# A change to a kernel

A Trainium2 kernel in raw Bass. Each change is traced through the code before it is run; then its result is given, and at the end why.

## The inputs

From the reference program:

~~~python
kernel_name = 'mk_seq_postln_d1_jaxref_r8_5f2724'
_drawn_inputs = setup_inputs
def setup_inputs(seed: int=0):
    np.random.seed(seed)
    _w = jnp.asarray
    def _L0_attn_setup():
        import jax, jax.numpy as jnp
        import numpy as np
        D_MODEL = 128
        N_HEADS = 16
        HEAD_DIM = D_MODEL // N_HEADS
        key = jax.random.key(seed)
        ks = jax.random.split(key, 5)
        x = jax.random.normal(ks[0], (2, 256, D_MODEL), dtype=jnp.float32)
        s_in = 1.0 / np.sqrt(D_MODEL)
        qkv_w = jax.random.uniform(ks[1], (3 * D_MODEL, D_MODEL), jnp.float32, -s_in, s_in)
        qkv_b = jax.random.uniform(ks[2], (3 * D_MODEL,), jnp.float32, -s_in, s_in)
        out_w = jax.random.uniform(ks[3], (D_MODEL, D_MODEL), jnp.float32, -s_in, s_in)
        out_b = jax.random.uniform(ks[4], (D_MODEL,), jnp.float32, -s_in, s_in)
        return {'x': x, 'qkv_w': qkv_w, 'qkv_b': qkv_b, 'out_w': out_w, 'out_b': out_b}
    _L0_attn_in = _L0_attn_setup()
    def _L0_ffn_setup():
        import jax, jax.numpy as jnp
        import numpy as np
        E = 8
        TOPK = 2
        def _moe_forward(x, Wg, W1, W2, W3):
            B, S, D = x.shape
            xt = x.reshape(-1, D)
            T = xt.shape[0]
            logits = xt @ Wg.T
            scores = jax.nn.softmax(logits, axis=-1)
            w, idx = jax.lax.top_k(scores, TOPK)
            w = w / (w.sum(axis=-1, keepdims=True) + 1e-20)
            cw = jnp.zeros((T, E), xt.dtype).at[jnp.arange(T)[:, None], idx].add(w)
            h = jax.nn.silu(jnp.einsum('td,ehd->teh', xt, W1)) * jnp.einsum('td,ehd->teh', xt, W3)
            out = jnp.einsum('teh,edh->ted', h, W2)
            y = jnp.einsum('te,ted->td', cw, out)
            return y.reshape(B, S, D)
        key = jax.random.key(seed)
        k0, k1, k2, k3, k4 = jax.random.split(key, 5)
        B, S, D, H = (1, 256, 128, 352)
        scale = 0.02
        x = jax.random.normal(k0, (B, S, D), jnp.float32)
        Wg = jax.random.normal(k1, (E, D), jnp.float32) * scale
        W1 = jax.random.normal(k2, (E, H, D), jnp.float32) * scale
        W2 = jax.random.normal(k3, (E, D, H), jnp.float32) * scale
        W3 = jax.random.normal(k4, (E, H, D), jnp.float32) * scale
        return {'x': x, 'Wg': Wg, 'W1': W1, 'W2': W2, 'W3': W3}
    _L0_ffn_in = _L0_ffn_setup()
    _d = {'L0_attn_x': _L0_attn_in['x'], 'L0_attn_qkv_w': _L0_attn_in['qkv_w'], 'L0_attn_qkv_b': _L0_attn_in['qkv_b'], 'L0_attn_out_w': _L0_attn_in['out_w'], 'L0_attn_out_b': _L0_attn_in['out_b'], 'L0_ffn_Wg': _L0_ffn_in['Wg'], 'L0_ffn_W1': _L0_ffn_in['W1'], 'L0_ffn_W2': _L0_ffn_in['W2'], 'L0_ffn_W3': _L0_ffn_in['W3']}
    _x0 = _d['L0_attn_x']
    _d['L0_attn_x'] = jax.random.normal(jax.random.fold_in(jax.random.key(seed), 1), (32, 256, 128), dtype=_x0.dtype)
    del _x0
    return _d
def setup_inputs(seed=0):
    import zlib
    import numpy as np
    out = dict(_drawn_inputs(seed))
    spreads = {}
    factors = {'L0_ffn_Wg': 8.0, 'L0_ffn_W1': 8.0, 'L0_ffn_W2': 8.0, 'L0_ffn_W3': 8.0}
    for name, (base, spread) in spreads.items():
        noise = np.random.default_rng([zlib.crc32(name.encode()), seed]).standard_normal(out[name].shape)
        drawn = base * np.exp(spread * noise) if base else spread * noise
        out[name] = jnp.asarray(drawn.astype(out[name].dtype))
    for name, factor in factors.items():
        out[name] = (out[name] * factor).astype(out[name].dtype)
    return out
~~~

## The kernel

This version passes the check below. Parts that the changes do not touch are left out, as marked.

~~~python
import numpy as np
from contextlib import ExitStack
import concourse.bass as bass
from concourse import mybir
F32 = mybir.dt.float32
F32R = mybir.dt.float32r
BF16 = mybir.dt.bfloat16
I32 = mybir.dt.int32
ALU = mybir.AluOpType
ACT = mybir.ActivationFunctionType
AX = mybir.AxisListType
P = 128
D = 128
L = 256
BLOCKS = L // P
HEADS, HEAD_DIM = 16, 8
GROUP = 4
# ... lines 18 to 23 left out
EXPERTS, TOPK, HIDDEN = 8, 2, 352
TAKEN = -3.0e38
EPS = 1e-5
# ... lines 27 to 31 left out
        for s, rows in enumerate(parts.values()):
# ... lines 33 to 42 left out
    def ring(self, off, size=2):
        return ((self.b if self.b is not None else self.u) + off) % size
    def has(self, off):
        return self.b is None or 0 <= self.b + off < self.n
    def value(self, scale, plus):
        if (scale, plus) not in self.values:
            self.values[scale, plus] = self.eng.snap(self.base * scale + plus)
        return self.values[scale, plus]
    def index(self, off, scale=1):
        if self.b is not None:
            return (self.b + off) * scale
        return self.value(scale, (self.u + off) * scale)
    def wait(self, sem, off, per=1):
        if self.b is None or 0 <= self.b + off < self.n:
            self.eng.wait_ge(sem, self.index(off + 1, per))
            if self.alone:
                self.settle()
# ... lines 60 to 62 left out
    def wait_landed(self, sems, off, dmas=1):
# ... lines 64 to 71 left out
def visits(eng, n, body, unroll, lead, tail, ahead):
    first = -(-tail // unroll) * unroll
    count = max(0, (n - ahead - first) // unroll)
# ... lines 75 to 86 left out
TASKS = [
    [[("pack_k0", 1)], [("pack_k1", 1)], [("project", -2)]],
    [[("pack_q0", 1)], [("pack_q1", 1)], [("values", 1), ("heads0", -1)]],
    [[("heads1", -1)], [("split", 2)], [("centred", -2)]],
    [[("mixed", -1)], [], [("router", -2)]],
]
# ... lines 93 to 99 stand in the diff
    xt_v = xt.rearrange("d (b t) -> b d t", t=L)
    spent = kept["spent"]
    ctx = ExitStack()
    with ctx:
        def sb(name, shape, dt=F32):
            return ctx.enter_context(nc.sbuf_tensor(name, shape, dt))
        def sem(name):
            spent.append(nc.alloc_semaphore(name=name))
            return spent[-1]
        wqkv_sb = sb("wqkv_sb", [P, 3 * D])
        bqk_sb = sb("bqk_sb", [P, 2])
        bv_sb = sb("bv_sb", [P, D])
        wo_sb = sb("wo_sb", [P, D])
        bo_sb = sb("bo_sb", [P, BLOCKS * D])
        wg_sb = sb("wg_sb", [P, EXPERTS])
        sel_f = sb("sel_f", [P, GROUPS * 4 * P])
# ... lines 116 to 121 stand in the diff
        xt_sb = sb("xt_sb", [P, 2, L])
        xb = sb("xb", [P, BLOCKS * D])
        split = {k: sb(k, [P, L], F32R) for k in ("qh", "ql", "kh", "kl")}
# ... lines 125 to 135 left out
        heads = sb("heads", [P, BLOCKS, D])
        heads_t = sb("heads_t", [P, L])
        y = sb("y", [P, BLOCKS, D])
        stats = sb("stats", [P, BLOCKS, 6])
# ... lines 140 to 145 stand in the diff
        ps_m = ctx.enter_context(nc.psum_tensor("ps_m", [P, 2, 512], F32))
        loaded = sem("loaded")
        consts_ready = sem("consts_ready")
# ... lines 149 to 163 left out
        shift_taken = [sem(f"shift_taken{g}") for g in range(GROUPS)]
        taken = {t: sem(f"taken_{t}") for t, _ in ORDER}
        high_ready = sem("high_ready")
# ... lines 167 to 172 stand in the diff
        def shift_group(g):
            return (g - 1 + LAG) % GROUPS, (g - 1 + LAG) // GROUPS
        def two_before(sem_of, it, h, off):
# ... lines 176 to 180 left out
        S_BANK = [[(3 * g + k) % 2 for k in range(3)] for g in range(GROUPS)]
        N_CONST_LOADS = 8
        @block.sync
        def _(sp):
            for dst, src in ((wqkv_sb[:], wqkv), (bqk_sb[:], bqk), (bv_sb[:], bv), (wo_sb[:], wo), (bo_sb[:], bo),
                             (wg_sb[:], wg), (sel_f[:], sel), (cst[:], consts)):
                sp.dma_start(dst, src).then_inc(loaded, 16)
            def visit(it):
                def load_xt(off):
                    sp.dma_start(xt_sb[:, it.ring(off), :], xt_v[it.index(off)]).then_inc(xt_landed[it.ring(off)], 16)
# ... lines 191 to 267 left out
        def _(act):
            act.wait_ge(loaded, 16 * N_CONST_LOADS)
            def copy_out(it, task, off, dst, src, bias=None):
                it.wait(made[task], off)
                if bias is None:
                    act.activation(dst, src, ACT.Copy).then_inc(taken[task], 1)
                else:
                    act.activation(dst, src, ACT.Identity, bias=bias).then_inc(taken[task], 1)
            def task(it, name, off):
                p = it.ring(off)
                bank = ps_m[:, BANK_OF[name], :]
# ... lines 279 to 288 left out
                if name == "split":
# ... lines 290 to 292 left out
                    act.activation(split["kh"][:], bank[:, L:2 * L], ACT.Identity,
                                   bias=bqk_sb[:, 1:2]).then_inc(high_ready, 1)
                if name == "mixed":
                    it.wait(made["project"], off - 1)
                    copy_out(it, name, off, heads_t[:], bank[:, 0:L])
                if name == "centred":
# ... lines 299 to 306 stand in the diff
                act.activation(shift_t[:, h % 2, :], shift_columns(h), ACT.Copy).then_inc(shift_taken[h], 1)
            def visit(it):
                for g in range(GROUPS):
# ... lines 310 to 312 left out
                    if it.has(0):
                        it.wait(st_done[g], 0)
                        it.wait(pv_done[(g + 2) % GROUPS], 0 if g >= 2 else -1)
                        act.activation(probs[:, g % 2, :], ps_st[:].rearrange("p k f -> p (k f)"), ACT.Exp,
                                       scale=float(HEAD_DIM) ** -0.5).then_inc(exp_done[g], 1)
# ... lines 318 to 321 left out
                    if it.has(off):
# ... lines 323 to 325 left out
                        act.activation(out_t[:, p, h, :], ps_o[:, 0:L], ACT.Copy).then_inc(out_t_ready[h], 1)
# ... lines 327 to 331 left out
        def _(dve):
# ... lines 333 to 337 left out
            def task(it, name, off):
# ... lines 339 to 347 left out
                if name == "values":
# ... lines 349 to 357 left out
                    last.then_inc(taken[name], 1)
                if name in ("heads0", "heads1"):
# ... lines 360 to 366 left out
                    nc.vector.tensor_tensor(
                        heads[:, k, :].rearrange("p (h d) -> p h d", d=HEAD_DIM), v[:, :, 0:HEAD_DIM],
                        rsum[:, k, :].rearrange("p (h o) -> p h o", o=1).to_broadcast([P, HEADS, HEAD_DIM]),
                        ALU.mult).then_inc(taken[name], 1)
                if name == "project":
# ... lines 372 to 374 left out
                    nc.vector.tensor_tensor(y[:].rearrange("p k d -> p (k d)"), bank[:, 0:BLOCKS * D], xb[:],
                                            ALU.add).then_inc(taken[name], 1)
                    it.wait(taken[name], off)
                    for k in range(BLOCKS):
                        last = nc.vector.bn_stats(stats[:, k, :], y[:, k, :])
                    last.then_inc(stats_ready, 1)
                    it.wait(stats_ready, off)
                    it.settle()
# ... lines 383 to 399 stand in the diff
                        nc.vector.tensor_copy(shift[:, h % 2, 0, :, :], m).then_inc(shift_hi[h], 1)
                        it.wait(shift_hi[h], off)
                        nc.vector.tensor_tensor(shift[:, h % 2, 1, :, :], m, shift[:, h % 2, 0, :, :].bitcast(F32),
                                                ALU.subtract).then_inc(shift_ready[h], 1)
# ... lines 404 to 408 left out
        def _(pe):
            pe.wait_ge(loaded, 16 * N_CONST_LOADS)
            pe.wait_ge(consts_ready, 2 + GROUP)
            mm = nc.tensor.matmul
            def task(it, name, off):
                p = it.ring(off)
                bank = ps_m[:, BANK_OF[name], :]
                at = ORDER.index((name, off))
                if it.b is None:
                    before, boff = ORDER[(at - 2) % len(ORDER)]
                    it.wait(taken[before], boff if at >= 2 else boff - 1)
                else:
                    found = False
                    for back in range(2, 4 * len(ORDER), 2):
                        before, boff = ORDER[(at - back) % len(ORDER)]
                        boff += (at - back) // len(ORDER)
                        if not found and it.has(boff):
                            it.wait(taken[before], boff)
                            found = True
# ... lines 428 to 523 left out
            def visit(it):
                for g in range(GROUPS):
# ... lines 526 to 539 left out
                    if it.has(voff):
                        weighted(it, g, vh, voff)
# ... lines 542 to 603 stand in the diff
                sp.dma_start(raw[:], w).then_inc(landed, 16)
# ... lines 605 to 645 stand in the diff
            done = [0]
            def chain(instruction):
                done[0] += 1
# ... lines 649 to 684 stand in the diff
            chain(v.tensor_tensor(starts[:], ends[:], needed[:], ALU.subtract))
            chain(v.tensor_scalar(starts[:], starts[:], float(P), None, ALU.mult))
            for e in range(E):
# ... lines 688 to 708 stand in the diff
            chain(v.tensor_tensor(score[1][:], e_gap[:], score[0][:], ALU.mult))
            chain(v.tensor_tensor(den[:], score[0][:], score[1][:], ALU.add))
# ... lines 711 to 765 stand in the diff
    RING, IDX = 4, 8
    CHUNKS = [(c, min(P, HIDDEN - c)) for c in range(0, HIDDEN, P)]
    ctx = ExitStack()
    with ctx:
        def sb(name, shape, dt=F32):
            return ctx.enter_context(nc.sbuf_tensor(name, shape, dt))
        def sem(name):
            return ctx.enter_context(nc.semaphore(name))
# ... lines 774 to 789 left out
        gathered = [sem(f"gathered{i}") for i in range(RING)]
        scattered = [sem(f"scattered{i}") for i in range(RING)]
        block = ctx.enter_context(nc.Block())
        pace = dict(unroll=IDX, lead=4, tail=2, ahead=4)
        @block.gpsimd
        def _(pool):
            def visit(it):
                if it.has(3):
                    it.wait(idx_ready, 3)
                    it.wait(x_turned, 3 - RING)
                    pool.indirect_dma_start(
                        out=xg[:, it.ring(3, RING), :], out_offset=None, in_=x1_rows,
                        in_offset=bass.IndirectOffsetOnAxis(ap=idx[:, it.ring(3, IDX), 0:1], axis=0),
                    ).then_inc(gathered[it.ring(3, RING)], 16)
                if it.has(-2):
                    it.wait(y_taken, -2)
                    pool.indirect_dma_start(
                        out=out_rows, out_offset=bass.IndirectOffsetOnAxis(ap=idx[:, it.ring(-2, IDX), 1:2], axis=0),
                        in_=rows_out[:, it.ring(-2, RING), :], in_offset=None,
                    ).then_inc(scattered[it.ring(-2, RING)], 16)
# ... lines 810 to 814 left out
            def visit(it):
                if it.has(0):
                    it.wait(a_done, 0)
                    it.wait(h_ready, -2)
                    act.activation(act_a[:, it.ring(0), :], ps_a[:, it.ring(0), 0:HIDDEN], ACT.Silu).then_inc(a_taken, 1)
                if it.has(1):
                    it.wait(x_turned, 1)
                    it.wait(b_done, -1)
                    act.activation(x_high[:, it.ring(1), :], ps_x[:, 0:P], ACT.Copy).then_inc(high_taken, 1)
                if it.has(-2):
                    it.wait(y_done, -2)
                    it.wait_landed(scattered, -2 - RING)
                    act.activation(rows_out[:, it.ring(-2, RING), :], ps_y[:, 0:D], ACT.Copy).then_inc(y_taken, 1)
# ... lines 828 to 907 left out
def combine(nc, eps, kept, picked_rows, out):
    x1, weight = kept["y"], kept["weight"]
    tiles = x1.shape[1]
    C = 4
    BY_ACT = 1
    RING, LOADS = 4, 8
    AHEAD = 6
# ... lines 915 to 920 left out
    with ctx:
        def sb(name, shape, dt=F32):
            return ctx.enter_context(nc.sbuf_tensor(name, shape, dt))
        def sem(name):
            return ctx.enter_context(nc.semaphore(name))
        pick = sb("pick", [P, LOADS, TOPK, C, D])
# ... lines 927 to 931 left out
        deviation, scale, offset = (sb(k, [P, RING, C]) for k in ("deviation", "scale", "offset"))
        landed = [sem(f"landed{i}") for i in range(LOADS)]
        stored = [sem(f"stored{i}") for i in range(RING)]
        weighed_ready = [sem(f"weighed_ready{k}") for k in range(TOPK)]
# ... lines 936 to 940 left out
        pace = dict(unroll=LOADS, lead=AHEAD, tail=2, ahead=AHEAD)
        @block.sync
        def _(sp):
            def visit(it):
                if it.has(AHEAD):
                    it.wait(weighed_ready[TOPK - 1], AHEAD - LOADS)
                    for k in range(TOPK):
                        sp.dma_start(pick[:, it.ring(AHEAD, LOADS), k, :, :], picked[k][it.index(AHEAD)]).then_inc(
                            landed[it.ring(AHEAD, LOADS)], 16)
                if it.has(-1):
                    it.wait(act_normal, -1)
                    it.wait(dve_normal, -1)
                    sp.dma_start(out_v[it.index(-1)], normal[:, it.ring(-1, RING), :, :]).then_inc(
# ... lines 954 to 960 stand in the diff
                if it.has(3):
                    it.wait(weighed_ready[TOPK - 1], 3 - RING)
                    pool.tensor_copy(w_chunk[:, it.ring(3, RING), :, :],
                                     weight[:, :, bass.ds(it.index(3, C), C)]).then_inc(w_ready, 1)
                if it.has(1):
                    r = it.ring(1, RING)
                    it.wait(weighed_ready[0], 1)
                    it.wait(z_ready, 1 - RING)
                    pool.tensor_tensor(part[:, r, :, :].rearrange("p t d -> p (t d)"),
                                       weighed[:, r, 0, :, :].rearrange("p t d -> p (t d)"),
                                       x1_flat[:, bass.ds(it.index(1, C * D), C * D)], ALU.add).then_inc(part_ready, 1)
            visits(pool, n, visit, **pace)
        @block.scalar
        def _(act):
            def visit(it):
                if it.has(2):
                    r = it.ring(2, RING)
                    it.wait_landed(landed, 2, TOPK)
                    it.wait(w_ready, 2)
                    it.wait(z_ready, 2 - RING)
                    for k in range(TOPK):
                        for t in range(C):
                            last = act.activation(weighed[:, r, k, t, :], pick[:, it.ring(2, LOADS), k, t, :], ACT.Copy,
                                                  scale=w_chunk[:, r, k, t:t + 1])
                        last.then_inc(weighed_ready[k], 1)
                if it.has(0):
                    r = it.ring(0, RING)
                    it.wait(z_mv_ready, 0)
                    act.activation(deviation[:, r, :], z_mv[:, r, :, 1], ACT.Sqrt, bias=eps).then_inc(deviation_ready, 1)
# ... lines 990 to 999 left out
        def _(dve):
            v = nc.vector
            def visit(it):
# ... lines 1003 to 1026 left out
                if it.has(-1):
                    it.wait(offset_ready, -1)
                    it.wait_landed(stored, -1 - RING)
# ... lines 1030 to 1034 left out
def build(nc, x, xt, wqkv, bqk, bv, wo, bo, wg, sel, consts, w1, w3, w2, out):
    tokens = x.shape[0]
    tiles = tokens // P
    places = -(-(tiles * TOPK + EXPERTS - 1) // 8) * 8
# ... lines 1039 to 1041 left out
    with ctx:
        def sb(name, shape, dt=F32):
            return ctx.enter_context(nc.sbuf_tensor(name, shape, dt))
        cst = sb("cst", [P, consts.shape[1]])
        at = columns(tiles, places)
        def consts_at(name):
            return cst[:, at[name][0]:at[name][1]]
# ... lines 1049 to 1055 stand in the diff
        kept.update(w_high=[sb(f"w{k}_high", [P, EXPERTS * HIDDEN], F32R) for k in (1, 3)],
                    w_low=[sb(f"w{k}_low", [P, EXPERTS * HIDDEN], F32R) for k in (1, 3)],
                    w2=sb("w2_sb", [P, -(-HIDDEN // P) * EXPERTS * D]))
        routing(nc, consts_at, w1, w3, w2, kept, x1_rows)
        experts(nc, consts_at("ident"), kept, x1_rows, picked_rows)
        combine(nc, consts_at("eps"), kept, picked_rows, out)
def columns(tiles, places):
    widths = {"ident": P, "mask": P, "shift_rows": 1, "before": P, "iota": max(P, places), "less_8": EXPERTS,
              "numbers": TOPK * tiles, "partition": 1, "spare": places, "eps": 1}
    at, out = 0, {}
# ... lines 1066 to 1070 left out
def table(tiles, places):
    at = columns(tiles, places)
    out = np.zeros((P, at["end"][0]), np.float32)
    def put(name, value):
        out[:, at[name][0]:at[name][1]] = value
# ... lines 1076 to 1085 stand in the diff
    return out
def layout(inputs):
    def f(a):
        return np.ascontiguousarray(np.asarray(a))
    x = f(inputs["L0_attn_x"]).reshape(-1, D)
    tiles = x.shape[0] // P
    places = -(-(tiles * TOPK + EXPERTS - 1) // 8) * 8
# ... lines 1093 to 1103 left out
def kernel(**inputs):
# ... lines 1105 to 1108 left out
    shape = np.asarray(inputs["L0_attn_x"]).shape
# ... lines 1110 to 1115 left out
~~~

## The check

Each version is built for the chip and then run in the instruction-level simulator with its race detector on. The run must end, and the outputs must be finite and agree with the reference within bounds. A version can fail by a data race, a semaphore race, a deadlock, NaN or inf, wrong values, a read of memory that it has not written, or a refusal by the build. The simulator fills memory that was never written with NaN and refuses most reads of bytes that still belong to an earlier tile.

## Change 1, to the kernel above

~~~diff
--- before.py
+++ after.py
@@ -93,7 +93,7 @@
 ORDER = [t for step in TASKS for part in step for t in part]
 BANK_OF = {t[0]: i % 2 for i, t in enumerate(ORDER)}
 def attention(nc, x, xt, wqkv, bqk, bv, wo, bo, wg, sel, cst, consts, kept):
-    y_all, mv_all, logits = kept["y"], kept["mv"], kept["logits"]
+    y_all, mv_all, choice = kept["y"], kept["mv"], kept["choice"]
     tokens = x.shape[0]
     n = tokens // L
     x_v = x.rearrange("(b k p) d -> b p k d", k=BLOCKS, p=P)
@@ -116,6 +116,7 @@
         sel_r = sb("sel_r", [P, GROUPS, 4, P], F32R)
         ident = cst[:, 0:P]
         ones_rows = cst[:, 2 * P:2 * P + 1]
+        less_8 = kept["less_8"]
         ident_bf = sb("ident_bf", [P, P], BF16)
         mask_bf = sb("mask_bf", [P, GROUP, P], BF16)
         x_sb = sb("x_sb", [P, 2, BLOCKS * D])
@@ -140,6 +141,9 @@
         mv = sb("mv", [P, BLOCKS, 2])
         yc = sb("yc", [P, BLOCKS, D])
         yc_t = sb("yc_t", [P, L])
+        chosen = sb("chosen_b", [P, 2, BLOCKS, choice.shape[2]])
+        hit = sb("hit_b", [P, 2, BLOCKS, EXPERTS])
+        rest = sb("rest_b", [P, BLOCKS, EXPERTS])
         ps_s = ctx.enter_context(nc.psum_tensor("ps_s", [P, 2, 512], F32))
         ps_st = ctx.enter_context(nc.psum_tensor("ps_st", [P, 3, 512], F32))
         ps_o = ctx.enter_context(nc.psum_tensor("ps_o", [P, 512], F32))
@@ -167,6 +171,9 @@
         rsum_ready = [sem(f"rsum_ready{i}") for i in range(BLOCKS)]
         xb_ready = sem("xb_ready")
         stats_ready, mv_ready, yc_ready, y_kept = map(sem, ("stats_ready", "mv_ready", "yc_ready", "y_kept"))
+        CHOICE_STEPS = 10
+        pick_marked = sem("pick_marked")
+        choice_step = [sem(f"choice_step{i}") for i in range(CHOICE_STEPS)]
         block = ctx.enter_context(nc.Block())
         def scores_group(g):
             return (g + LAG) % GROUPS, (g + LAG) // GROUPS
@@ -299,8 +306,9 @@
                     it.wait(made["router"], off - 1)
                     copy_out(it, name, off, yc_t[:], bank[:, 0:L])
                 if name == "router":
-                    copy_out(it, name, off, logits[:].rearrange("p t e -> p (t e)")[
-                        :, bass.ds(it.index(off, EXPERTS * BLOCKS), EXPERTS * BLOCKS)], bank[:, 0:EXPERTS * BLOCKS])
+                    it.wait(choice_step[-1], off - 2)
+                    copy_out(it, name, off, chosen[:, p, :, 0:EXPERTS],
+                             bank[:, 0:EXPERTS * BLOCKS].rearrange("p (k e) -> p k e", e=EXPERTS))
             def take_shift(it, h, off):
                 it.wait(shift_made[h], off)
                 it.wait(shift_landed[(h + 2) % GROUPS], off if h >= 2 else off - 1, 16)
@@ -383,17 +391,51 @@
                     for k in range(BLOCKS):
                         last = nc.vector.bn_aggr(mv[:, k, :], stats[:, k, :])
                     last.then_inc(mv_ready, 1)
+            numbers = less_8.rearrange("p (o e) -> p o e", o=1).to_broadcast([P, BLOCKS, EXPERTS])
+            def choose(it, step):
+                off = -3
+                if not it.has(off) or step >= CHOICE_STEPS:
+                    return
+                v, p = nc.vector, it.ring(off)
+                lg = chosen[:, p, :, 0:EXPERTS]
+                k, what = divmod(step, 5) if step < CHOICE_STEPS - 1 else (None, None)
+                it.wait(choice_step[step - 1] if step else taken["router"], off)
+                def column(c):
+                    return chosen[:, p, :, EXPERTS + c:EXPERTS + c + 1]
+                def over_experts(a):
+                    return a.to_broadcast([P, BLOCKS, EXPERTS])
+                cur = rest[:] if k == 1 else lg
+                if k is None:
+                    last = v.tensor_copy(choice[:].rearrange("p t c -> p (t c)")[
+                        :, bass.ds(it.index(off, BLOCKS * choice.shape[2]), BLOCKS * choice.shape[2])],
+                        chosen[:, p, :, :].rearrange("p k c -> p (k c)"))
+                elif what == 0:
+                    last = v.tensor_reduce(out=column(k), in_=cur, axis=AX.X, op=ALU.max)
+                elif what == 1:
+                    last = v.tensor_tensor(hit[:, 0, :, :], cur, over_experts(column(k)), ALU.is_equal)
+                elif what == 2:
+                    last = v.tensor_tensor(hit[:, 1, :, :], hit[:, 0, :, :], numbers, ALU.mult)
+                elif what == 3:
+                    last = v.tensor_reduce(out=column(2 + k), in_=hit[:, 1, :, :], axis=AX.X, op=ALU.min)
+                elif k == 0:
+                    v.tensor_tensor(hit[:, 0, :, :], numbers, over_experts(column(2)), ALU.is_equal).then_inc(
+                        pick_marked, 1)
+                    it.wait(pick_marked, off)
+                    last = v.scalar_tensor_tensor(rest[:], hit[:, 0, :, :], TAKEN, lg, ALU.mult, ALU.add)
+                last.then_inc(choice_step[step], 1)
             def visit(it):
                 for g in range(GROUPS):
                     h, off = scores_group(g)
-                    if it.has(off):
-                        for k in range(3):
+                    for k in range(3):
+                        choose(it, 3 * g + k)
+                        if it.has(off):
                             it.wait(s_done[h][k], off)
                             bank = ps_s[:, S_BANK[h][k], :]
                             src = bank.rearrange("p (h t) -> p h t", t=P if k == 0 else L)
                             dst = neg_max[:, h % 2, 0, :] if k == 0 else neg_max[:, h % 2, 1, 2 * k - 2:2 * k]
                             nc.vector.tensor_reduce(out=dst, in_=src, axis=AX.X, op=ALU.max,
                                                     negate=True).then_inc(max_done[h][k], 1)
+                    if it.has(off):
                         two_before(shift_made, it, h, off)
                         it.wait(max_done[h][2], off)
                         m = neg_max[:, h % 2, :, :].rearrange("p k j -> p j k")
@@ -542,62 +584,62 @@
                     tasks(it, g, 2)
             visits(pe, n, visit, unroll=2, lead=2, tail=3, ahead=3)
 def routing(nc, consts_at, w1, w3, w2, kept, x1_rows):
-    y_all, mv_all, logits = kept["y"], kept["mv"], kept["logits"]
+    y_all, mv_all, choice = kept["y"], kept["mv"], kept["choice"]
     weight, pairs, expert_of = kept["weight"], kept["pairs"], kept["expert_of"]
-    tiles = logits.shape[1]
+    tiles = choice.shape[1]
     places = pairs.shape[1]
     tokens = tiles * P
     E = EXPERTS
     STORE = 8
+    TURN = 4
+    turns = tiles // TURN
+    HALF = TURN // 2 * TOPK
     ctx = ExitStack()
     with ctx:
         def sb(name, shape, dt=F32):
             return ctx.enter_context(nc.sbuf_tensor(name, shape, dt))
         def sem(name):
             return ctx.enter_context(nc.semaphore(name))
-        var_eps, std, rstd = (sb(k, [P, tiles]) for k in ("var_eps", "std", "rstd"))
-        lg, lg2, hit, diff = (sb(k, [P, tiles, E]) for k in ("lg", "lg2", "hit", "diff"))
+        std, rstd = (sb(k, [P, tiles]) for k in ("std", "rstd"))
+        hit, diff, expo = (sb(k, [P, tiles, E]) for k in ("hit", "diff", "expo"))
         oh = [sb(f"oh{k}", [P, tiles, E]) for k in range(TOPK)]
-        top = [sb(f"top{k}", [P, tiles]) for k in range(TOPK)]
-        first = sb("first", [P, tiles])
-        gap = sb("gap", [P, tiles])
-        expo = sb("expo", [P, tiles, E])
-        e_gap = sb("e_gap", [P, tiles])
-        total, rtotal, den = (sb(k, [P, tiles]) for k in ("total", "rtotal", "den"))
+        gap, e_gap, total, rtotal, den = (sb(k, [P, tiles]) for k in ("gap", "e_gap", "total", "rtotal", "den"))
         score = [sb(f"score{k}", [P, tiles]) for k in range(TOPK)]
         chosen = sb("chosen", [P, E, tiles], BF16)
         ones_bf = sb("ones_bf", [P, P], BF16)
         before_bf = sb("before_bf", [P, P], BF16)
-        iota_bf = sb("iota_bf", [P, max(P, places)], BF16)
         ones = sb("ones", [P, tiles])
-        in_tile = sb("in_tile", [P, E, tiles])
         prior = sb("prior", [P, E, tiles])
         place = sb("place", [P, E, tiles])
         count, needed, ends, starts = (sb(k, [P, E]) for k in ("count", "needed", "ends", "starts"))
         needed_i = sb("needed_i", [P, E], I32)
-        at_place = sb("at_place", [P, TOPK, tiles])
-        at_i = sb("at_i", [P, TOPK, tiles], I32)
-        low_i, high_i = (sb(k, [P, TOPK, tiles], I32) for k in ("low_i", "high_i"))
-        low, high = (sb(k, [P, TOPK, tiles]) for k in ("low", "high"))
+        at_place = sb("at_place", [P, tiles, TOPK])
+        at_i, low_i, high_i = (sb(k, [P, tiles, TOPK], I32) for k in ("at_i", "low_i", "high_i"))
+        low = sb("low", [P, tiles * TOPK])
+        high = sb("high", [P, 2, tiles * TOPK])
         ge_end = sb("ge_end", [P, places, E])
         expert_f = sb("expert_f", [P, places])
-        one_hot = sb("one_hot", [P, 2, TOPK, P], BF16)
-        marked = sb("marked", [P, 2, TOPK, 2, places], BF16)
-        found = sb("found", [P, 2, places])
-        empty, row, over = (sb(k, [P, places]) for k in ("empty", "row", "over"))
+        high_turn = sb("high_turn", [P, 2, 2, TURN * TOPK])
+        distance = sb("distance", [P, 2, HALF * P])
+        square = sb("square", [P, 2, HALF * P])
+        one_hot = sb("one_hot", [P, 2, 2, HALF, P])
+        marked = sb("marked", [P, 2, TURN * TOPK, places])
+        found, empty, row, over = (sb(k, [P, places]) for k in ("found", "empty", "row", "over"))
+        w_raw = [sb(f"w{k}_raw", w1.shape) for k in (1, 3)]
         ps_before = ctx.enter_context(nc.psum_tensor("ps_before", [P, 512], F32))
         ps_total = ctx.enter_context(nc.psum_tensor("ps_total", [P, 512], F32))
         ps_pairs = ctx.enter_context(nc.psum_tensor("ps_pairs", [P, 512], F32))
-        w_raw = [sb(f"w{k}_raw", w1.shape) for k in (1, 3)]
         step = sem("step")
-        high_done = sem("high_done")
-        var_ready, std_ready, rstd_ready, gaps_ready, exps_ready = map(
-            sem, ("var_ready", "std_ready", "rstd_ready", "gaps_ready", "exps_ready"))
-        chosen_ready, counted, hot_ready, pairs_done = map(sem, ("chosen_ready", "counted", "hot_ready", "pairs_done"))
-        scaled, x1_stored, weights_landed = sem("scaled"), sem("x1_stored"), sem("weights_landed")
+        ones_ready, picks_marked, std_ready, rstd_ready, gaps_ready, exps_ready = map(
+            sem, ("ones_ready", "picks_marked", "std_ready", "rstd_ready", "gaps_ready", "exps_ready"))
+        chosen_ready, counted, low_ready, high_ready, pairs_done = map(
+            sem, ("chosen_ready", "counted", "low_ready", "high_ready_r", "pairs_done"))
+        copied, distance_ready, squared, hot_by_act, hot_by_dve, marked_ready, hot_used = map(
+            sem, ("copied", "distance_ready", "squared", "hot_by_act", "hot_by_dve", "marked_ready", "hot_used"))
+        scaled, x1_stored, w2_landed, high_done = map(sem, ("scaled", "x1_stored", "w2_landed", "high_done"))
         raw_landed = [sem(f"raw_landed{k}") for k in (1, 3)]
-        PICKS = {f"hot_used{k}": sem(f"hot_used{k}") for k in range(TOPK)}
         block = ctx.enter_context(nc.Block())
+        pace = dict(unroll=2, lead=1, tail=2, ahead=1)
         @block.sync
         def _(sp):
             for raw, w, landed in zip(w_raw, (w1, w3), raw_landed):
@@ -605,41 +647,67 @@
             for i, c in enumerate(range(0, HIDDEN, P)):
                 n = min(P, HIDDEN - c)
                 sp.dma_start(kept["w2"][0:n, i * EXPERTS * D:(i + 1) * EXPERTS * D], w2[c:c + n, :]).then_inc(
-                    weights_landed, 16)
+                    w2_landed, 16)
             rows = x1_rows.rearrange("(c t p) d -> c p t d", p=P, t=STORE)
             with sp.Fori(0, tiles // STORE) as c:
-                ready, landed = sp.snap(c + 1), sp.snap(c * 16 + 16)
+                ready, landed = sp.snap(c * (STORE // TURN) + STORE // TURN), sp.snap(c * 16 + 16)
                 sp.wait_ge(scaled, ready)
                 sp.dma_start(rows[c], y_all[:].rearrange("p (c t) d -> p c t d", t=STORE)[:, c, :, :]).then_inc(
                     x1_stored, 16)
                 sp.wait_ge(x1_stored, landed)
                 sp.nop(nofuse=True)
-            sp.wait_ge(weights_landed, 16 * -(-HIDDEN // P))
+            sp.wait_ge(w2_landed, 16 * -(-HIDDEN // P))
         @block.gpsimd
         def _(pool):
+            pool.memset(ones_bf[:], 1.0).then_inc(ones_ready, 1)
+            pool.tensor_copy(before_bf[:], consts_at("before")).then_inc(ones_ready, 1)
+            pool.memset(ones[:], 1.0).then_inc(ones_ready, 1)
+            pool.tensor_copy(high[:, 1, :], consts_at("numbers")).then_inc(high_ready, 1)
             nc.clear_and_free_semaphores(kept["spent"])
-            for i, (raw, high, low) in enumerate(zip(w_raw, kept["w_high"], kept["w_low"])):
+            pool.wait_ge(low_ready, 1)
+            pool.wait_ge(high_ready, 2)
+            def visit(it):
+                if it.has(1):
+                    r = it.ring(1)
+                    it.wait(marked_ready, -1)
+                    pool.tensor_copy(high_turn[:, r, :, :],
+                                     high[:, :, bass.ds(it.index(1, TURN * TOPK), TURN * TOPK)]).then_inc(copied, 1)
+                    it.wait(squared, -1)
+                    pool.tensor_tensor(
+                        distance[:, r, :].rearrange("p (j q) -> p j q", q=P),
+                        consts_at("iota")[:, 0:P].rearrange("p (o q) -> p o q", o=1).to_broadcast([P, HALF, P]),
+                        low[:, bass.ds(it.index(1, TURN * TOPK), HALF)].rearrange(
+                            "p (j o) -> p j o", o=1).to_broadcast([P, HALF, P]), ALU.subtract).then_inc(distance_ready, 1)
+            visits(pool, turns, visit, **pace)
+            for i, (raw, high_part, low_part) in enumerate(zip(w_raw, kept["w_high"], kept["w_low"])):
                 pool.wait_ge(high_done, i + 1)
-                pool.tensor_tensor(low[:], raw[:], high[:].bitcast(F32), ALU.subtract)
+                pool.tensor_tensor(low_part[:], raw[:], high_part[:].bitcast(F32), ALU.subtract)
         @block.scalar
         def _(act):
-            for raw, high, landed in zip(w_raw, kept["w_high"], raw_landed):
-                act.wait_ge(landed, 16)
-                act.activation(high[:], raw[:], ACT.Copy).then_inc(high_done, 1)
-            act.wait_ge(var_ready, 1)
-            act.activation(std[:], var_eps[:], ACT.Sqrt).then_inc(std_ready, 1)
+            act.activation(std[:], mv_all[:, :, 1], ACT.Sqrt, bias=consts_at("eps")).then_inc(std_ready, 1)
             act.wait_ge(gaps_ready, 1)
             act.activation(expo[:].rearrange("p t e -> p (t e)"), diff[:].rearrange("p t e -> p (t e)"),
                            ACT.Exp).then_inc(exps_ready, 1)
             act.activation(e_gap[:], gap[:], ACT.Exp).then_inc(exps_ready, 1)
-            act.wait_ge(rstd_ready, 1)
-            with act.Fori(0, tiles // STORE) as c:
-                for t in range(STORE):
-                    at = c * STORE + t
-                    last = act.activation(y_all[:].rearrange("p t d -> p (t d)")[:, bass.ds(at * D, D)],
-                                          y_all[:].rearrange("p t d -> p (t d)")[:, bass.ds(at * D, D)],
-                                          ACT.Identity, scale=rstd[:, bass.ds(at, 1)])
-                last.then_inc(scaled, 1)
+            y_flat = y_all[:].rearrange("p t d -> p (t d)")
+            for raw, high_part, landed in zip(w_raw, kept["w_high"], raw_landed):
+                act.wait_ge(landed, 16)
+                act.activation(high_part[:], raw[:], ACT.Copy).then_inc(high_done, 1)
+            def visit(it):
+                if it.has(0):
+                    for t in range(TURN):
+                        rows = y_flat[:, t * D:][:, bass.ds(it.index(0, TURN * D), D)]
+                        last = act.activation(rows, rows, ACT.Identity,
+                                              scale=rstd[:, t:][:, bass.ds(it.index(0, TURN), 1)])
+                    last.then_inc(scaled, 1)
+                    r = it.ring(0)
+                    it.wait(distance_ready, 0)
+                    act.activation(square[:, r, :], distance[:, r, :], ACT.Square).then_inc(squared, 1)
+                    it.wait(squared, 0)
+                    it.wait(hot_used, -2)
+                    act.activation(one_hot[:, r, 0, :, :].rearrange("p j q -> p (j q)"), square[:, r, :], ACT.Relu,
+                                   scale=-1.0, bias=1.0).then_inc(hot_by_act, 1)
+            visits(act, turns, visit, **pace)
         @block.vector
         def _(dve):
             v = nc.vector
@@ -649,36 +717,27 @@
                 instruction.then_inc(step, 1)
                 dve.wait_ge(step, done[0])
             def over_experts(a):
+                return a.to_broadcast([P, tiles, E])
+            def column(c):
+                return choice[:, :, E + c:E + c + 1]
+            def spread(a):
                 return a.rearrange("p (t o) -> p t o", o=1).to_broadcast([P, tiles, E])
             numbers = consts_at("less_8").rearrange("p (o e) -> p o e", o=1).to_broadcast([P, tiles, E])
-            v.memset(ones_bf[:], 1.0)
-            v.memset(ones[:], 1.0)
-            v.tensor_copy(iota_bf[:], consts_at("iota"))
-            v.tensor_copy(before_bf[:], consts_at("before"))
-            v.tensor_scalar(var_eps[:], mv_all[:, :, 1], EPS, None, ALU.add).then_inc(var_ready, 1)
+            for k in range(TOPK):
+                v.tensor_tensor(oh[k][:], numbers, over_experts(column(TOPK + k)), ALU.is_equal).then_inc(picks_marked, 1)
+            dve.wait_ge(picks_marked, TOPK)
+            v.tensor_tensor(chosen[:].rearrange("p e t -> p t e"), oh[0][:], oh[1][:], ALU.add).then_inc(chosen_ready, 1)
             dve.wait_ge(std_ready, 1)
             v.reciprocal(rstd[:], std[:]).then_inc(rstd_ready, 1)
+            v.tensor_tensor(diff[:], choice[:, :, 0:E], over_experts(column(0)), ALU.subtract)
+            chain(v.tensor_tensor(gap[:].rearrange("p (t o) -> p t o", o=1), column(1), column(0), ALU.subtract))
             dve.wait_ge(rstd_ready, 1)
-            chain(v.tensor_tensor(lg[:], logits[:], over_experts(rstd[:]), ALU.mult))
-            cur = lg
-            for k in range(TOPK):
-                chain(v.tensor_reduce(out=top[k][:], in_=cur[:], axis=AX.X, op=ALU.max))
-                chain(v.tensor_tensor(hit[:], cur[:], over_experts(top[k][:]), ALU.is_equal))
-                chain(v.tensor_tensor(hit[:], hit[:], numbers, ALU.mult))
-                chain(v.tensor_reduce(out=first[:], in_=hit[:], axis=AX.X, op=ALU.min))
-                chain(v.tensor_tensor(oh[k][:], numbers, over_experts(first[:]), ALU.is_equal))
-                if k == 0:
-                    chain(v.scalar_tensor_tensor(lg2[:].rearrange("p t e -> p (t e)"),
-                                                 oh[0][:].rearrange("p t e -> p (t e)"), TAKEN,
-                                                 lg[:].rearrange("p t e -> p (t e)"), ALU.mult, ALU.add))
-                    cur = lg2
-            chain(v.tensor_tensor(gap[:], top[1][:], top[0][:], ALU.subtract))
-            v.tensor_tensor(diff[:], lg[:], over_experts(top[0][:]), ALU.subtract).then_inc(gaps_ready, 1)
-            v.tensor_tensor(chosen[:].rearrange("p e t -> p t e"), oh[0][:], oh[1][:], ALU.add).then_inc(chosen_ready, 1)
+            v.tensor_tensor(gap[:], gap[:], rstd[:], ALU.mult)
+            v.tensor_tensor(diff[:], diff[:], spread(rstd[:]), ALU.mult).then_inc(gaps_ready, 1)
             dve.wait_ge(counted, 2)
-            flat = "p e t -> p (e t)"
-            chain(v.tensor_copy(in_tile[:].rearrange(flat), ps_total[:, 0:E * tiles]))
-            chain(v.tensor_reduce(out=count[:], in_=in_tile[:], axis=AX.X, op=ALU.add))
+            dve.wait_ge(ones_ready, 3)
+            in_tile = ps_total[:, 0:E * tiles].rearrange("p (e t) -> p e t", t=tiles)
+            chain(v.tensor_reduce(out=count[:], in_=in_tile, axis=AX.X, op=ALU.add))
             chain(v.tensor_scalar(needed_i[:], count[:], 1.0 / P, (P - 1.0) / (2 * P), ALU.mult, ALU.add))
             chain(v.tensor_copy(needed[:], needed_i[:]))
             chain(v.tensor_tensor_scan(ends[:], ones[:, 0:E], needed[:], 0.0, ALU.mult, ALU.add))
@@ -688,21 +747,38 @@
                 last = v.tensor_tensor_scan(prior[:, e, :], ones[:], in_tile[:, e, :], starts[:, e:e + 1],
                                             ALU.mult, ALU.add)
             chain(last)
-            chain(v.tensor_tensor(prior[:], prior[:], in_tile[:], ALU.subtract))
+            flat = "p e t -> p (e t)"
             chain(v.tensor_tensor(place[:].rearrange(flat), prior[:].rearrange(flat), ps_before[:, 0:E * tiles], ALU.add))
             for k in range(TOPK):
                 chain(v.tensor_tensor(hit[:], oh[k][:], place[:].rearrange("p e t -> p t e"), ALU.mult))
-                chain(v.tensor_reduce(out=at_place[:, k, :], in_=hit[:], axis=AX.X, op=ALU.add))
+                chain(v.tensor_reduce(out=at_place[:, :, k], in_=hit[:], axis=AX.X, op=ALU.add))
             chain(v.tensor_copy(at_i[:], at_place[:]))
             v.tensor_single_scalar(out=low_i[:], in_=at_i[:], scalar=P - 1, op=ALU.bitwise_and)
             chain(v.tensor_single_scalar(out=high_i[:], in_=at_i[:], scalar=7, op=ALU.arith_shift_right))
-            v.tensor_copy(low[:], low_i[:])
-            chain(v.tensor_copy(high[:], high_i[:]))
+            v.tensor_copy(low[:], low_i[:].rearrange("p t k -> p (t k)")).then_inc(low_ready, 1)
+            v.tensor_copy(high[:, 0, :], high_i[:].rearrange("p t k -> p (t k)")).then_inc(high_ready, 1)
+            dve.wait_ge(low_ready, 1)
+            def visit(it):
+                if it.has(0):
+                    r = it.ring(0)
+                    it.wait(hot_used, -2)
+                    v.tensor_tensor(
+                        one_hot[:, r, 1, :, :],
+                        consts_at("iota")[:, 0:P].rearrange("p (o q) -> p o q", o=1).to_broadcast([P, HALF, P]),
+                        low[:, HALF:][:, bass.ds(it.index(0, TURN * TOPK), HALF)].rearrange(
+                            "p (j o) -> p j o", o=1).to_broadcast([P, HALF, P]), ALU.is_equal).then_inc(hot_by_dve, 1)
+                    it.wait(copied, 0)
+                    for j in range(TURN * TOPK):
+                        last = v.tensor_scalar(marked[:, r, j, :], consts_at("iota")[:, 0:places],
+                                               high_turn[:, r, 0, j:j + 1], high_turn[:, r, 1, j:j + 1],
+                                               ALU.is_equal, ALU.mult)
+                    last.then_inc(marked_ready, 1)
+            visits(dve, turns, visit, **pace)
             chain(v.tensor_tensor(
                 ge_end[:], consts_at("iota")[:, 0:places].rearrange("p (i o) -> p i o", o=1).to_broadcast([P, places, E]),
                 ends[:].rearrange("p (o e) -> p o e", o=1).to_broadcast([P, places, E]), ALU.is_ge))
             chain(v.tensor_reduce(out=expert_f[:], in_=ge_end[:], axis=AX.X, op=ALU.add))
-            chain(v.tensor_scalar(expert_of[:], expert_f[:], E - 1.0, None, ALU.min))
+            v.tensor_scalar(expert_of[:], expert_f[:], E - 1.0, None, ALU.min)
             dve.wait_ge(exps_ready, 2)
             chain(v.tensor_reduce(out=total[:], in_=expo[:], axis=AX.X, op=ALU.add))
             chain(v.reciprocal(score[0][:], total[:]))
@@ -711,55 +787,38 @@
             chain(v.tensor_scalar(den[:], den[:], 1e-20, None, ALU.add))
             chain(v.reciprocal(rtotal[:], den[:]))
             for k in range(TOPK):
-                chain(v.tensor_tensor(weight[:, k, :], score[k][:], rtotal[:], ALU.mult))
-            def pair(t, u, wait):
-                for k in range(TOPK):
-                    if wait is not None:
-                        dve.wait_ge(PICKS[f"hot_used{k}"], wait)
-                    def at(a):
-                        return a[:, k, t:t + 1] if isinstance(t, int) else a[:, k, bass.ds(t, 1)]
-                    number = consts_at("numbers")[:, k * tiles:(k + 1) * tiles]
-                    number = number[:, t:t + 1] if isinstance(t, int) else number[:, bass.ds(t, 1)]
-                    v.tensor_scalar(one_hot[:, u, k, :], iota_bf[:, 0:P], at(low), None, ALU.is_equal)
-                    v.tensor_scalar(marked[:, u, k, 0, :], iota_bf[:, 0:places], at(high), number, ALU.is_equal, ALU.mult)
-                    v.tensor_scalar(marked[:, u, k, 1, :], iota_bf[:, 0:places], at(high), consts_at("partition"), ALU.is_equal,
-                                    ALU.mult).then_inc(hot_ready, 1)
-            pair(0, 0, None)
-            pair(1, 1, None)
-            with dve.Fori(0, tiles // 2 - 1) as i:
-                for u in range(2):
-                    pair(dve.snap(i * 2 + (2 + u)), u, dve.snap(i * 2 + (1 + u)))
+                v.tensor_tensor(weight[:, k, :], score[k][:], rtotal[:], ALU.mult)
             dve.wait_ge(pairs_done, 1)
-            chain(v.tensor_copy(found[:].rearrange("p s i -> p (s i)"), ps_pairs[:, 0:2 * places]))
-            v.tensor_scalar(empty[:], found[:, 0, :], 0.0, None, ALU.is_equal)
-            chain(v.scalar_tensor_tensor(row[:], found[:, 0, :], float(P), found[:, 1, :], ALU.mult, ALU.add))
-            chain(v.tensor_scalar(over[:], row[:], float(P + tokens), -float(tokens), ALU.is_ge, ALU.mult))
-            chain(v.scalar_tensor_tensor(over[:], row[:], -float(P), over[:], ALU.add, ALU.add))
-            chain(v.tensor_scalar(pairs[:, :, 0], over[:], 0.0, None, ALU.max))
+            chain(v.tensor_copy(found[:], ps_pairs[:, 0:places]))
+            v.tensor_scalar(empty[:], found[:], 0.0, None, ALU.is_equal)
+            chain(v.tensor_scalar(over[:], found[:], float(P + tokens), -float(tokens), ALU.is_ge, ALU.mult))
+            chain(v.scalar_tensor_tensor(over[:], found[:], -float(P), over[:], ALU.add, ALU.add))
+            v.tensor_scalar(pairs[:, :, 0], over[:], 0.0, None, ALU.max)
             chain(v.tensor_tensor(empty[:], empty[:], consts_at("spare"), ALU.mult))
-            chain(v.tensor_tensor(row[:], row[:], empty[:], ALU.add))
-            chain(v.tensor_scalar(pairs[:, :, 1], row[:], -float(P), None, ALU.add))
+            chain(v.tensor_tensor(row[:], found[:], empty[:], ALU.add))
+            v.tensor_scalar(pairs[:, :, 1], row[:], -float(P), None, ALU.add)
         @block.tensor
         def _(pe):
             mm = nc.tensor.matmul
+            pe.wait_ge(ones_ready, 2)
             pe.wait_ge(chosen_ready, 1)
             rhs = chosen[:].rearrange("p e t -> p (e t)")
             mm(ps_total[:, 0:E * tiles], ones_bf[:], rhs, start=True, stop=True).then_inc(counted, 1)
             mm(ps_before[:, 0:E * tiles], before_bf[:], rhs, start=True, stop=True).then_inc(counted, 1)
-            def pair(u, ready, first=False, last=False):
-                for k in range(TOPK):
-                    pe.wait_ge(hot_ready, ready[k])
-                    ins = mm(ps_pairs[:, 0:2 * places], one_hot[:, u, k, :],
-                             marked[:, u, k, :, :].rearrange("p s i -> p (s i)"),
-                             start=first and k == 0, stop=last and k == TOPK - 1)
-                    ins.then_inc(pairs_done if last and k == TOPK - 1 else PICKS[f"hot_used{k}"], 1)
-            pair(0, (1, 2), first=True)
-            pair(1, (3, 4))
-            with pe.Fori(0, tiles // 2 - 2) as i:
-                for u in range(2):
-                    pair(u, [pe.snap(i * 4 + (5 + 2 * u + k)) for k in range(TOPK)])
-            pair(0, (2 * tiles - 3, 2 * tiles - 2))
-            pair(1, (2 * tiles - 1, 2 * tiles), last=True)
+            def visit(it):
+                if it.has(0):
+                    r = it.ring(0)
+                    it.wait(marked_ready, 0)
+                    it.wait(hot_by_act, 0)
+                    it.wait(hot_by_dve, 0)
+                    for j in range(TURN * TOPK):
+                        last = mm(ps_pairs[:, 0:places], one_hot[:, r, j // HALF, j % HALF, :], marked[:, r, j, :],
+                                  start=it.b == 0 and j == 0, stop=it.b == turns - 1 and j == TURN * TOPK - 1)
+                    last.then_inc(hot_used, 1)
+                    if it.b == turns - 1:
+                        pe.wait_ge(hot_used, turns)
+                        pe.nop().then_inc(pairs_done, 1)
+            visits(pe, turns, visit, unroll=2, lead=0, tail=2, ahead=1)
 def experts(nc, ident, kept, x1_rows, out_rows):
     w2, pairs, expert_of = (kept[k] for k in ("w2", "pairs", "expert_of"))
     n = pairs.shape[1]
@@ -954,7 +1013,7 @@
                         stored[it.ring(-1, RING)], 16)
             visits(sp, n, visit, **pace)
             for i in range(RING):
-                sp.wait_ge(stored[i], 16 * (n // RING))
+                sp.wait_ge(stored[i], 16 * len(range(i, n, RING)))
         @block.gpsimd
         def _(pool):
             def visit(it):
@@ -1049,7 +1108,8 @@
         kept = {
             "spent": [],
             "y": sb("y_all", [P, tiles, D]), "mv": sb("mv_all", [P, tiles, 2]),
-            "logits": sb("logits", [P, tiles, EXPERTS]), "weight": sb("weight", [P, TOPK, tiles]),
+            "choice": sb("choice", [P, tiles, EXPERTS + 2 * TOPK]), "less_8": consts_at("less_8"),
+            "weight": sb("weight", [P, TOPK, tiles]),
             "pairs": sb("pairs", [P, places, 2], I32), "expert_of": sb("expert_of", [P, places], I32),
         }
         attention(nc, x, xt, wqkv, bqk, bv, wo, bo, wg, sel, cst, consts, kept)
@@ -1076,10 +1136,11 @@
     put("ident", np.eye(P))
     put("mask", np.triu(np.full((P, P), MASKED), 1))
     out[SHIFT_ROW:SHIFT_ROW + 2, at["shift_rows"][0]] = 1
-    put("before", np.triu(np.ones((P, P)), 1))
+    put("before", np.triu(np.ones((P, P)), 1) - 1)
     put("iota", np.arange(at["iota"][1] - at["iota"][0]))
     put("less_8", np.arange(EXPERTS) - EXPERTS)
-    put("numbers", 1 + np.arange(TOPK * tiles))
+    tile, pick = np.divmod(np.arange(TOPK * tiles), TOPK)
+    put("numbers", (1 + tile + tiles * pick) * P + np.arange(P)[:, None])
     put("eps", EPS)
     put("partition", np.arange(P)[:, None])
     put("spare", P + TOPK * tiles * P + np.arange(P)[:, None] + P * np.arange(places))
~~~

### Trace

1. Hunks, in order.
 - Attention takes `choice` [P, 64, 12] instead of `logits`, and a `less_8` view of `cst`.
 - New SBUF `chosen_b`, `hit_b`, `rest_b`; new semaphores `pick_marked` and `choice_step[0..9]`.
 - ACT "router" writes `chosen[:, p, :, 0:8]` after a wait on `choice_step[-1]`.
 - DVE gains `choose`, called 12 times a visit.
 - Routing buffers are reshaped: pair-major `at_place`, `low`, `high`; fp32 `one_hot`, `marked`; new `high_turn`, `distance`, `square`; new semaphores.
 - SP waits `scaled` in turns.
 - Pool makes constants and runs `visits`.
 - ACT reorders its work and makes half the one-hots.
 - DVE uses stored picks and reads `ps_total` directly.
 - PE sums into `ps_pairs[:, 0:places]`.
 - Combine's final wait, `kept`, and tables `before` and `numbers` change.

2. Sizes: tokens = 32*256 = 8192, n = 32, tiles = 64, places = ceil(135/8)*8 = 136, turns = 16, HALF = 4. For routing, `first` = 2 and `count` = (16-1-2)//2 = 6, so the dynamic visits are 2..13 and the rest carry a static `b`.

3. `choose` steps. `divmod(step, 5)` gives steps 0-4 for k=0, steps 5-8 for k=1, and step 9 is the copy. The slots 3*g+k run 0..11, and 10 and 11 return. Step 0 writes column 8, step 3 column 10, step 4 `rest`, step 5 column 9, step 8 column 11. Step 9 copies 12 columns a tile, all written by then. Routing reads `E + 0`, `E + 1`, `E + TOPK + k`, the same columns. Each step waits for its predecessor, and step 4 waits `pick_marked` between its two operations, so no DVE read is stale.

4. Can ACT overwrite `chosen` too early? Block m is written at visit m+2 in slot m%2 and read by DVE at visit m+3 (`off = -3`). ACT at m+4 writes the slot for block m+2 and waits `choice_step[-1]` at off-2, block m. That closes it. `hit` and `rest` are single, but only DVE touches them, and the next block's step 1, the first to write `hit`, waits `choice_step[0]`, which DVE's step 0 increments after all steps of the earlier block.

5. Does the new wait make a cycle? DVE visit b waits for the router copy ACT makes in visit b-1. ACT's own wait there is for block b-5's choice, done by DVE in visit b-2. PE's scores for visit b-1 need maxima DVE has already given in visit b-1. No printed edge leads from ACT visit b-1 back to DVE visit b. The order inside ACT's group is left out. The DVE and ACT `visits` arguments are also left out; off -3 needs a tail of at least 3, and the printed PE call has `tail=3`. With that, `first` = 4 and ACT's dynamic wait value starts at 4-4+1 = 1.

6. Does `less_8` land before use? `choose` first waits `taken["router"]`, and ACT waited `16 * N_CONST_LOADS` before anything. The bytes have landed. The `scalar_tensor_tensor` now has a partition and two free dims, with `lg` stepping 12; three-dim patterns hold it. `tensor_reduce` writes [P, 2, 1], two elements a partition for two rows of eight. Counts agree, and the shape check of the builder is not printed.

7. Picks on unscaled logits: `rstd` is positive, so the order stays. `gap` and `diff` are multiplied by `rstd` afterwards. The `chain` on `gap` also covers the earlier `diff` write, since VectorE's queue is strict FIFO (the Trainium skill, PSUM page). `dve.wait_ge(rstd_ready, 1)` precedes the multiply. `gaps_ready` sits on the later of the two writes.

8. ACT lost its wait on `rstd_ready`, yet scales `y_all` by `rstd`. It waited `gaps_ready`, incremented by DVE after DVE waited `rstd_ready`. The ordering carries over. `std` uses `bias=consts_at("eps")`, a [P, 1] pointer loaded during attention.

9. Place arithmetic. `before` is now 0 for k < m and -1 elsewhere, so `ps_before` = (chosen above m) - (total in tile). The inclusive scan plus this equals the old value (scan - total + above); the removed subtraction is repaid. Values 0, -1 and 1 are exact in bf16. `ps_total` is the single PSUM input of the reduce and of each scan; `ones` and `starts` are SBUF. The VectorE limit of one PSUM tensor input holds. DVE's `counted >= 2` precedes these reads, so PE is not in those banks.

10. Constants. Pool increments `ones_ready` three times: `ones_bf`, `before_bf`, `ones`. PE waits 2 and needs the first two; DVE waits 3. Could value 2 be met by another pair? All increments are Pool's, and its queue is strict FIFO, so 2 means the first two. `high_ready` gets one increment from Pool and one from DVE, and is waited at the full 2. `picks_marked` is waited at its full 2 by DVE itself. These are unambiguous.

11. Pool `visits`. At b=-1: block 0, slot 0, waits at index -2 skipped. At b=0: block 1, slot 1. At b=1: block 2, slot 0, waits `marked_ready` for block 0 (value 1) before `high_turn`, and `squared` >= 1 before `distance`. Middle b=8: block 9, slot 1, last used by block 7, waits 8. Last b=14: block 15, slot 1, waits for block 13. The overwrites are guarded. No Pool instruction reads another core's fresh output: the copies and the subtract stay in their partitions.

12. ACT and DVE `visits`. ACT waits `distance_ready` 0, squares, waits `squared` 0, then waits `hot_used` -2 and writes `one_hot[:, r, 0]`. DVE waits `hot_used` -2, writes `one_hot[:, r, 1]`, waits `copied` 0, writes `marked[:, r, j]`. DVE reads `low` after `low_ready`. With |d| <= 127, d² is at most 16129 and exact, and Relu(1-d²) is 1 only for d=0. The 1.0 bias is a constant the ACTIVATE accepts as an immediate.

13. PE. At b=0 the group starts at j=0 only; at b=15, static, it stops at j=7. The dynamic body has `it.b` None, so `start` and `stop` are False. `one_hot[r, j//4, j%4]`: j 0-3 come from `low` at 8b, j 4-7 from `low[:, 4:]` at 8b; `high_turn` has all eight in order, so pairs match. Operands are both fp32, output 136 columns in one bank. Does the `nop` signal too soon? The Trainium skill's PSUM page warns that a trailing nop's increment is no completion signal, but `pe.wait_ge(hot_used, turns)` stands before it, and the 16th increment is attached to the last matmul. That closes the warning.

14. Does a cycle exist here? Block b's matmuls need ACT, DVE and Pool for b; ACT and DVE need PE for b-2, and Pool needs DVE's `marked_ready` and ACT's `squared` for b-2. ACT starts its turns after `high_done` work, which depends only on loads. Pool waits `high_done` only after its turns, and ACT reached it before its own turns. DVE needs nothing from ACT's turns except through `hot_used`. There is no cycle.

15. Table: index t*2+k holds (1+t+64k)*128+p, at most 16511, exact. It equals the old `row`. Empty stays 0 since the least number is 128. The later formulas subtract `tokens` for the second pick and P as before. `found`, `over` and `row` reads follow chains; the final unchained `pairs` writes are read only after the block ends, as are `weight` and `expert_of`.

16. SP: chunk c of 8 tiles needs turns 2c and 2c+1, value 2c+2; c=0 waits 2, c=7 waits 16. Combine: n = 16, `len(range(i, 16, 4))` = 4, unchanged.

17. Space: `kept` 38,496, `cst` 3,180, split weights and w2 57,344, routing about 77,000 bytes, in all about 176,000 of about 212,800. Attention grows about 1.4 KiB. Semaphores grow by 11 in attention and 7 in routing, live together; the full count cannot be formed from the printed lines. A name clash for `low_ready` cannot be settled either, though `high_ready_r` avoids the printed one.

18. No fault follows from the printed lines. The riskiest new access is ACT's write of `chosen` against DVE's delayed reads, closed by `it.wait(choice_step[-1], off - 2)`. Remaining doubt lies in the DVE tail, semaphore count and builder shape checks. The forecast is a pass.

Verdict before the run: it passes the check (chance of passing: 80 in 100).

### Result

The version passed the check.

## Why change 1 passed

A near version was refused by the build:

~~~text
AssertionError: tensor_tensor on nc.gpsimd: is_ge with in0 dt.float32, in1 dt.float32 and out dt.float32 has no Pool-engine datapath: with a floating-point out the Pool engine runs only pow, or add, subtract and mult on floating-point inputs (neuron-cc: NCC_IBIR766 "the Pool engine only supports pow/add/subtract/mult for float TensorTensor", or NCC_IXCG966 / NCC_IXCG083 when in0 is a 32- or 64-bit integer); use nc.vector.tensor_tensor
  line 1179, in kernel: build(nc, out=out, **args)
  line 1124, in build: routing(nc, consts_at, w1, w3, w2, kept, x1_rows)
  line 661, in routing: @block.gpsimd
  line 669, in _: pool.tensor_tensor(
~~~

From that version to this one (the hunks that bear on the fault; 3 others are left out):

~~~diff
--- before.py
+++ after.py
@@ -631,7 +631,6 @@
         ps_pairs = ctx.enter_context(nc.psum_tensor("ps_pairs", [P, 512], F32))
         step = sem("step")
-        ones_ready, picks_marked, std_ready, rstd_ready, gaps_ready, exps_ready, ends_ready, ge_end_ready = map(
-            sem, ("ones_ready", "picks_marked", "std_ready", "rstd_ready", "gaps_ready", "exps_ready", "ends_ready",
-                  "ge_end_ready"))
+        ones_ready, picks_marked, std_ready, rstd_ready, gaps_ready, exps_ready = map(
+            sem, ("ones_ready", "picks_marked", "std_ready", "rstd_ready", "gaps_ready", "exps_ready"))
         chosen_ready, counted, low_ready, high_ready, pairs_done = map(
             sem, ("chosen_ready", "counted", "low_ready", "high_ready_r", "pairs_done"))
@@ -666,9 +665,4 @@
             pool.tensor_copy(high[:, 1, :], consts_at("numbers")).then_inc(high_ready, 1)
             nc.clear_and_free_semaphores(kept["spent"])
-            pool.wait_ge(ends_ready, 1)
-            pool.tensor_tensor(
-                ge_end[:], consts_at("iota")[:, 0:places].rearrange("p (i o) -> p i o", o=1).to_broadcast([P, places, E]),
-                ends[:].rearrange("p (o e) -> p o e", o=1).to_broadcast([P, places, E]), ALU.is_ge).then_inc(
-                    ge_end_ready, 1)
             pool.wait_ge(low_ready, 1)
             pool.wait_ge(high_ready, 2)
@@ -753,6 +747,5 @@
                 last = v.tensor_tensor_scan(prior[:, e, :], ones[:], in_tile[:, e, :], starts[:, e:e + 1],
                                             ALU.mult, ALU.add)
-            last.then_inc(ends_ready, 1)
-            chain(v.nop())
+            chain(last)
             flat = "p e t -> p (e t)"
             chain(v.tensor_tensor(place[:].rearrange(flat), prior[:].rearrange(flat), ps_before[:, 0:E * tiles], ALU.add))
@@ -782,5 +775,7 @@
                     last.then_inc(marked_ready, 1)
             visits(dve, turns, visit, **pace)
-            dve.wait_ge(ge_end_ready, 1)
+            chain(v.tensor_tensor(
+                ge_end[:], consts_at("iota")[:, 0:places].rearrange("p (i o) -> p i o", o=1).to_broadcast([P, places, E]),
+                ends[:].rearrange("p (o e) -> p o e", o=1).to_broadcast([P, places, E]), ALU.is_ge))
             chain(v.tensor_reduce(out=expert_f[:], in_=ge_end[:], axis=AX.X, op=ALU.add))
             v.tensor_scalar(expert_of[:], expert_f[:], E - 1.0, None, ALU.min)
~~~

The place that could most easily break is the work newly given to Pool. In routing it runs memsets, copies and `tensor_tensor` with `ALU.subtract` for `distance` and `low_part`, all on SBUF with float output. One-hot comparison stays off Pool: ACT makes half with Square and Relu, DVE the other half with `ALU.is_equal`.

The near version sent `ge_end` to Pool as `pool.tensor_tensor(..., ALU.is_ge)`. The message names the pair: `is_ge` with float32 inputs and output has no Pool datapath; with a floating-point output only pow, add, subtract and mult run there, the last three on floating-point inputs. This version puts the comparison back as `chain(v.tensor_tensor(... ALU.is_ge))` and drops `ends_ready`, `ge_end_ready` and `chain(v.nop())`. The rule comes from the message; the skill pages list no permitted ALU operations for Pool. The kernel before change 1 also kept this comparison on DVE.

The double-buffered turns hold through waits on `marked_ready`, `squared` and `hot_used`: block 15's slot in `high_turn` waits for block 13. `pairs_done` follows `pe.wait_ge(hot_used, turns)`. The near build was refused, so its other differences were not run.

On a chip. No chip run of this version is shown, and a pass in the simulator leaves that open.

The trace in hindsight. The forecast was right. Steps 11 to 14 carry most of it, with 4 for the choice buffer, yet step 11 tests Pool's slots and cores and never whether `ALU.subtract` is legal on Pool, the rule the near version broke.

Step 14 says ACT's turns follow work "which depends only on loads". False: ACT's queue first passes `act.wait_ge(gaps_ready, 1)`. DVE gives that needing only `std_ready` from another engine, so no cycle arises. The step's claim that DVE needs ACT's turns only through `hot_used` is also too narrow: DVE waits `copied`, and Pool's queue gives it for block b behind its wait on `squared` for block b-3. That wait reaches back to an earlier block, so it makes no cycle either.

The space sum recounts: 38,496 + 3,180 + 57,344 + 76,992 = 176,012 bytes. Step 5 rested on left-out `visits` arguments and ACT order. The pass settles the simulator-side doubts on tail, semaphore count, the `low_ready` name and builder shapes.

To carry over. When elementwise work moves to Pool, check each ALU operation against its dtypes: with a floating-point `tensor_tensor` output the builder takes only pow, add, subtract and mult, so `tensor_tensor` comparisons with such an output stay on VectorE.
